# A change to a kernel

A Trainium2 kernel in Tile for eight cores. Each change is traced through the code before it is run; then its result is given, and at the end why.

## The inputs

From the reference program:

~~~python
kernel_name = 'mk_sandwich_d1_jaxref_r8_cbb9bd'
_drawn_inputs = setup_float32
def setup_float32(seed: int=0):
    np.random.seed(seed)
    _w = jnp.asarray
    def _L0_attn_setup():
        import jax, jax.numpy as jnp
        import numpy as np
        B, S, E, H = (2, 256, 512, 32)
        D = E // H
        ROPE_BASE = 10000.0
        MASK_VAL = -66504.0
        def _rope(x, cos, sin):
            x1, x2 = jnp.split(x, 2, axis=-1)
            return jnp.concatenate([x1 * cos - x2 * sin, x2 * cos + x1 * sin], axis=-1)
        key = jax.random.key(0)
        k1, k2, k3, k4, k5 = jax.random.split(key, 5)
        return {'hidden_states': jax.random.normal(k1, (B, S, E), dtype=jnp.float32), 'qkv_w': jax.random.normal(k2, (E, 3 * E), dtype=jnp.float32) * 0.02, 'qkv_b': jax.random.normal(k3, (3 * E,), dtype=jnp.float32) * 0.02, 'out_w': jax.random.normal(k4, (E, E), dtype=jnp.float32) * 0.02, 'out_b': jax.random.normal(k5, (E,), dtype=jnp.float32) * 0.02}
    _L0_attn_in = _L0_attn_setup()
    def _L0_ffn_setup():
        import jax, jax.numpy as jnp
        import numpy as np
        H = 512
        I = 256
        E = 16
        TOPK = 4
        SI = 256
        key = jax.random.key(0)
        ks = jax.random.split(key, 9)
        s = 0.02
        return {'hidden_states': jax.random.normal(ks[0], (2, 256, H), dtype=jnp.float32), 'gate_w': jax.random.normal(ks[1], (E, H), dtype=jnp.float32) * s, 'bias': jnp.zeros((E,), dtype=jnp.float32), 'Wg': jax.random.normal(ks[2], (E, I, H), dtype=jnp.float32) * s, 'Wu': jax.random.normal(ks[3], (E, I, H), dtype=jnp.float32) * s, 'Wd': jax.random.normal(ks[4], (E, H, I), dtype=jnp.float32) * s, 'Sg': jax.random.normal(ks[5], (SI, H), dtype=jnp.float32) * s, 'Su': jax.random.normal(ks[6], (SI, H), dtype=jnp.float32) * s, 'Sd': jax.random.normal(ks[7], (H, SI), dtype=jnp.float32) * s}
    _L0_ffn_in = _L0_ffn_setup()
    _d = {'L0_attn_hidden_states': _L0_attn_in['hidden_states'], 'L0_attn_qkv_w': _L0_attn_in['qkv_w'], 'L0_attn_qkv_b': _L0_attn_in['qkv_b'], 'L0_attn_out_w': _L0_attn_in['out_w'], 'L0_attn_out_b': _L0_attn_in['out_b'], 'L0_ffn_gate_w': _L0_ffn_in['gate_w'], 'L0_ffn_bias': _L0_ffn_in['bias'], 'L0_ffn_Wg': _L0_ffn_in['Wg'], 'L0_ffn_Wu': _L0_ffn_in['Wu'], 'L0_ffn_Wd': _L0_ffn_in['Wd'], 'L0_ffn_Sg': _L0_ffn_in['Sg'], 'L0_ffn_Su': _L0_ffn_in['Su'], 'L0_ffn_Sd': _L0_ffn_in['Sd']}
    _x0 = _d['L0_attn_hidden_states']
    _d['L0_attn_hidden_states'] = jax.random.normal(jax.random.fold_in(jax.random.key(0), 1), (2, 512, 512), dtype=_x0.dtype)
    del _x0
    return _d
def setup_float32(seed=0):
    import zlib
    import numpy as np
    out = dict(_drawn_inputs(seed))
    spreads = {'L0_ffn_bias': (0.0, 0.1)}
    factors = {}
    for name, (base, spread) in spreads.items():
        noise = np.random.default_rng([zlib.crc32(name.encode()), seed]).standard_normal(out[name].shape)
        drawn = base * np.exp(spread * noise) if base else spread * noise
        out[name] = jnp.asarray(drawn.astype(out[name].dtype))
    for name, factor in factors.items():
        out[name] = (out[name] * factor).astype(out[name].dtype)
    return out
def setup_inputs():
    return {k: jnp.asarray(v).astype(jnp.bfloat16) for k, v in setup_float32(0).items()}
~~~

## The kernel

This version passes the check below. Lines that stand in the diff are not repeated here, as marked.

~~~python
import numpy as np
import ml_dtypes
from concourse import mybir
import concourse.bass as bass
AF = mybir.ActivationFunctionType
ALU = mybir.AluOpType
AX = mybir.AxisListType
BF = mybir.dt.bfloat16
F32 = mybir.dt.float32
ALL = ("core_a", "core_b", "hbm")
GROUPS = [list(range(8))]
def input_shard_spec():
    return {
        "L0_ffn_Wg": (ALL, None, None),
        "L0_ffn_Wu": (ALL, None, None),
        "L0_ffn_Wd": (ALL, None, None),
    }
def _consts():
    bf = ml_dtypes.bfloat16
# ... lines 20 to 43 stand in the diff
    x = ins["L0_attn_hidden_states"]
    Wqkv, bqkv = ins["L0_attn_qkv_w"], ins["L0_attn_qkv_b"]
    Wo, bo = ins["L0_attn_out_w"], ins["L0_attn_out_b"]
    gate_w, gbias = ins["L0_ffn_gate_w"], ins["L0_ffn_bias"]
# ... lines 48 to 189 stand in the diff
                    ps = bigt()
                    for u in range(2):
                        r = r0 + 32 * u
                        T.matmul(ps[:, u, 0:n], lhsT=qS[r:r + 32, hb, 128 * i:128 * i + 128], rhs=kF[r:r + 32, hb, 0:n],
                                 start=True, stop=False)
                    for u in range(2):
# ... lines 196 to 293 stand in the diff
            y = smt((64, 512), tag="tok")
# ... lines 295 to 329 stand in the diff
                T.matmul(lg[:], lhsT=hT[:, k, :], rhs=gwT[:, k, :], start=(k == 0), stop=False)
            for k in range(4):
                T.matmul(lg[:], lhsT=lT[:, k, :], rhs=gwT[:, k, :], start=False, stop=(k == 3))
            th = dp.tile([64, 16], F32, name="th")
            A.activation(out=th[:], in_=lg[:], func=AF.Tanh, scale=0.5)
            sg = dp.tile([64, 16], F32, name="sg")
            V.tensor_scalar(out=sg[:], in0=th[:], scalar1=0.5, scalar2=0.5, op0=ALU.mult, op1=ALU.add)
            sc = dp.tile([64, 16], F32, name="sc")
            V.tensor_tensor(out=sc[:], in0=sg[:], in1=gb[:], op=ALU.add)
            m8 = dp.tile([64, 8], F32, name="m8")
            V.max(out=m8[:], in_=sc[:])
            sm4 = dp.tile([64, 1], F32, name="sm4")
            V.reduce_sum(out=sm4[:], in_=m8[:, 0:4], axis=AX.X)
            V.tensor_scalar(out=sm4[:], in0=sm4[:], scalar1=1e-20, scalar2=None, op0=ALU.add)
            ri = dp.tile([64, 1], F32, name="ri")
            V.reciprocal(out=ri[:], in_=sm4[:])
            m4 = dp.tile([64, 8], F32, name="m4")
            V.tensor_copy(out=m4[:, 0:4], in_=m8[:, 0:4])
            V.tensor_copy(out=m4[:, 4:8], in_=m8[:, 0:1].to_broadcast([64, 4]))
            rp = dp.tile([64, 16], F32, name="rp")
            V.match_replace(out=rp[:], in_to_replace=m4[:], in_values=sc[:], imm_value=1e30)
            pk = dp.tile([64, 16], F32, name="pk")
            V.tensor_scalar(out=pk[:], in0=rp[:], scalar1=1e29, scalar2=ri[:, 0:1], op0=ALU.is_ge, op1=ALU.mult)
            cw = dp.tile([64, 16], BF, name="cw")
            V.tensor_tensor(out=cw[:], in0=pk[:], in1=sc[:], op=ALU.mult)
            cp = smt((16, 64), BF, tag="tok")
# ... lines 356 to 425 stand in the diff
                cc.wait_inc(recv, inc, acquire=[fin[:]])
# ... lines 427 to 442 stand in the diff
~~~

## The check

Each version is built for the chip and then run in the instruction-level simulator with its race detector on. The run must end, and the outputs must be finite and agree with the reference within bounds. A version can fail by a data race, a semaphore race, a deadlock, NaN or inf, wrong values, a read of memory that it has not written, or a refusal by the build. The simulator fills memory that was never written with NaN and refuses most reads of bytes that still belong to an earlier tile. Tile gives a tile its slot at its first write; tiles of one tag take their slots in the order in which the code first writes them, while other ready work may be reordered; a deadlock over slots is found when the kernel is built.

## Change 1, to the kernel above

~~~diff
--- before.py
+++ after.py
@@ -20,24 +20,28 @@
     ident = np.eye(128, dtype=np.float32)
     p = np.arange(128)
     mask = np.where(p[None, :] > p[:, None], -66504.0, 0.0)
-    comb = ((p[:, None] // 32 == p[None, :] // 32) & (p[None, :] % 32 < 16)
-            & (p[:, None] % 16 == p[None, :] % 32))
     row0 = np.zeros((128, 128))
     row0[0, :] = 1.0
-    cb = np.concatenate([ident, mask, comb, row0], axis=1).astype(bf)
+    keep = (p[None, :] >= p[:, None]).astype(np.float32)
+    ind = (p[:, None] // 32 == np.arange(4)[None, :]).astype(np.float32)
+    d = p % 32
+    mats = []
+    for hb in range(2):
+        head = 4 * hb + p // 32
+        spread = ((p[:, None] == (16 * head + d)[None, :]) & (d < 16)[None, :]).astype(np.float32)
+        src = np.where(d < 8, 16 * head + d + 8, 16 * head + d - 8)
+        turn = ((p[:, None] == src[None, :]) & (d < 16)[None, :]) * np.where(d < 8, -1.0, 1.0)[None, :]
+        mats += [spread, turn]
+    cb = np.concatenate([ident, mask, row0, keep] + mats + [ind], axis=1).astype(bf)
     half = 8
     inv = (1.0 / np.float32(10000.0) ** (np.arange(half, dtype=np.float32) / np.float32(half))).astype(np.float32)
     ang = np.arange(512, dtype=np.float32)[:, None] * inv[None, :]
     cos, sin = np.cos(ang).T, np.sin(ang).T
-    tab = np.zeros((128, 513), dtype=np.float32)
-    for r in range(128):
-        c = r % 32
-        tab[r, :512] = 0.5 * (cos[c % 8] if c < 16 else sin[c % 8] * (-1.0 if c < 24 else 1.0))
-    tab[:, 512] = np.where(p % 32 == 16, -1.0, 0.0)
-    sel = np.zeros((2, 256))
-    sel[0, :128] = 1.0
-    sel[1, 128:] = 1.0
-    return cb, tab.astype(np.float32), sel.astype(bf)
+    tab = np.zeros((128, 1025), dtype=np.float32)
+    tab[:, 0:512] = 0.5 * cos[p % 8]
+    tab[:, 512:1024] = 0.5 * sin[p % 8]
+    tab[:, 1024] = np.where(p % 32 == 16, -1.0, 0.0)
+    return cb, tab.astype(np.float32)
 def kernel(tc, ins, outs):
     nc = tc.nc
     V, A, P, T = nc.vector, nc.scalar, nc.gpsimd, nc.tensor
@@ -48,142 +52,177 @@
     Wg, Wu, Wd = ins["L0_ffn_Wg"], ins["L0_ffn_Wu"], ins["L0_ffn_Wd"]
     Sg, Su, Sd = ins["L0_ffn_Sg"], ins["L0_ffn_Su"], ins["L0_ffn_Sd"]
     out = outs[0]
-    cb_np, tab_np, sel_np = _consts()
+    cb_np, tab_np = _consts()
     cb_d = nc.inline_tensor(cb_np, name="cbf")
     tab_d = nc.inline_tensor(tab_np, name="tabf")
-    sel_d = nc.inline_tensor(sel_np, name="self")
     pid_s = nc.sync.partition_id()
-    pid_a = nc.scalar.partition_id()
     b4 = nc.sync.snap((pid_s // 4) * 4)
     own = nc.sync.snap(pid_s)
-    hg_a = nc.scalar.snap((pid_a % 4) * 128)
+    hg = nc.sync.snap((pid_s % 4) * 128)
     with tc.sbuf_pool(name="w", bufs=1) as wp, tc.sbuf_pool(name="k", bufs=1) as kp, \
             tc.sbuf_pool(name="d", bufs=2) as dp, tc.psum_pool(name="big", bufs=2) as big, \
-            tc.psum_pool(name="sm", bufs=2) as sm:
+            tc.psum_pool(name="sm", bufs=1) as sm:
         def bigt():
             return big.tile([128, 2, 512], F32, name="bigt")
         def smt(shape=(128, 512), dt=F32, tag="att"):
             return sm.tile(list(shape), dt, name="ps_" + tag, tag=tag, bufs=2 if tag == "att" else 1)
-        cb = wp.tile([128, 512], BF, name="cb")
-        tab = wp.tile([128, 513], F32, name="tab")
-        sel = wp.tile([2, 256], BF, name="sel")
-        xb = wp.tile([128, 4, 512], BF, name="xb")
+        cb = wp.tile([128, 1028], BF, name="cb")
+        tab = wp.tile([128, 1025], F32, name="tab")
+        xx = wp.tile([128, 8, 512], BF, name="xx", tag="rf0")
+        xb, xn = xx[:, 0:4, :], xx[:, 4:8, :]
         wq = wp.tile([128, 4, 3, 128], BF, name="wq")
         bq = wp.tile([1, 3, 128], BF, name="bq")
+        wgu = wp.tile([128, 2, 2, 2, 512], BF, name="wgu", tag="rf1")
+        wgn, wun = wgu[:, 0], wgu[:, 1]
+        wdn = wp.tile([128, 2, 4, 256], BF, name="wdn")
+        wo = wp.tile([128, 4, 512], BF, name="wo")
+        bo_s = wp.tile([128, 512], BF, name="bo_s")
+        xo = wp.tile([64, 2, 512], BF, name="xo")
+        gw = wp.tile([16, 512], BF, name="gw")
+        gb = wp.tile([64, 16], BF, name="gb")
+        sdn = wp.tile([128, 4, 256], BF, name="sdn")
+        nc.scalar.dma_start(out=cb[:], in_=cb_d[:])
+        nc.scalar.dma_start(out=tab[:], in_=tab_d[:])
         xr = x.rearrange("b (q p) e -> p (b q) e", p=128)
         for q in range(4):
             nc.sync.dma_start(out=xb[:, q, :], in_=xr[:, bass.ds(b4 + q, 1), :])
         wr = Wqkv.rearrange("(k p) (s c) -> p k s c", p=128, s=3)
         br = bqkv.rearrange("(o s c) -> o s c", o=1, s=3)
         for s in range(3):
-            nc.scalar.dma_start(out=wq[:, :, s, :], in_=wr[:, :, s, bass.ds(hg_a, 128)])
-        nc.scalar.dma_start(out=bq[:], in_=br[:, :, bass.ds(hg_a, 128)])
-        nc.gpsimd.dma_start(out=cb[:], in_=cb_d[:])
-        nc.gpsimd.dma_start(out=tab[:], in_=tab_d[:])
-        nc.gpsimd.dma_start(out=sel[:], in_=sel_d[:])
-        ident, mask, comb, row0 = cb[:, 0:128], cb[:, 128:256], cb[:, 256:384], cb[:, 384:512]
-        ones = wp.tile([1, 128], BF, name="ones")
-        V.memset(ones[:], 1.0)
-        mh = wp.tile([128, 4], F32, name="mh")
-        V.memset(mh[:], -0.5)
-        wo = wp.tile([128, 4, 512], BF, name="wo")
+            nc.sync.dma_start(out=wq[:, :, s, :], in_=wr[:, :, s, bass.ds(hg, 128)])
+        nc.sync.dma_start(out=bq[:], in_=br[:, :, bass.ds(hg, 128)])
+        for e in range(2):
+            nc.sync.dma_start(out=wgn[:, e], in_=Wg[e].rearrange("(i p) h -> p i h", p=128))
+            nc.sync.dma_start(out=wun[:, e], in_=Wu[e].rearrange("(i p) h -> p i h", p=128))
+            nc.sync.dma_start(out=wdn[:, e], in_=Wd[e].rearrange("(k p) i -> p k i", p=128))
+        V.memset(bo_s[:], 0.0)
         nc.sync.dma_start(out=wo[:], in_=Wo.rearrange("(k p) n -> p k n", p=128))
-        bo_s = wp.tile([128, 512], BF, name="bo_s")
-        P.memset(bo_s[:], 0.0)
         nc.sync.dma_start(out=bo_s[0:1, :], in_=bo.rearrange("(o c) -> o c", o=1))
-        xo = wp.tile([64, 2, 512], BF, name="xo")
         xor = x.rearrange("b (h s j) e -> b j h s e", h=2, s=8)
         for b in range(2):
             for h in range(2):
                 nc.sync.dma_start(out=xo[32 * b:32 * b + 32, h, :], in_=xor[b, :, h, bass.ds(own, 1), :])
-        gw = wp.tile([16, 512], BF, name="gw")
         nc.sync.dma_start(out=gw[:], in_=gate_w[:, :])
-        gb = wp.tile([64, 16], BF, name="gb")
         nc.sync.dma_start(out=gb[:], in_=gbias[:].partition_broadcast(64))
-        wgn = wp.tile([128, 2, 2, 512], BF, name="wgn")
-        wun = wp.tile([128, 2, 2, 512], BF, name="wun")
-        wdn = wp.tile([128, 2, 4, 256], BF, name="wdn")
-        sgn = wp.tile([128, 2, 512], BF, name="sgn")
-        sun = wp.tile([128, 2, 512], BF, name="sun")
-        sdn = wp.tile([128, 4, 256], BF, name="sdn")
-        nc.sync.dma_start(out=wgn[:], in_=Wg.rearrange("e (i p) h -> p e i h", p=128))
-        nc.sync.dma_start(out=wun[:], in_=Wu.rearrange("e (i p) h -> p e i h", p=128))
-        nc.sync.dma_start(out=wdn[:], in_=Wd.rearrange("e (k p) i -> p e k i", p=128))
-        nc.sync.dma_start(out=sgn[:], in_=Sg.rearrange("(i p) h -> p i h", p=128))
-        nc.sync.dma_start(out=sun[:], in_=Su.rearrange("(i p) h -> p i h", p=128))
         nc.sync.dma_start(out=sdn[:], in_=Sd.rearrange("(k p) i -> p k i", p=128))
-        def ln_stats(src_list, n, name):
-            p = src_list[0].shape[0]
-            st = kp.tile([p, n, 6], F32, name=name + "_st")
-            mv = kp.tile([p, n, 2], F32, name=name + "_mv")
-            ve = kp.tile([p, n], F32, name=name + "_ve")
-            rs = kp.tile([p, n], F32, name=name + "_rs")
-            for i, s in enumerate(src_list):
-                V.bn_stats(out=st[:, i, :], in_=s)
-                V.bn_aggr(out=mv[:, i, :], in_=st[:, i, :])
-            V.tensor_scalar(out=ve[:], in0=mv[:, :, 1], scalar1=1e-5, scalar2=None, op0=ALU.add)
-            P.tensor_tensor(out=rs[:], in0=ve[:], in1=mh[:p, :n], op=ALU.pow)
+        ident, mask, row0, keep = (cb[:, 128 * i:128 * i + 128] for i in range(4))
+        spread = (cb[:, 512:640], cb[:, 768:896])
+        turn = (cb[:, 640:768], cb[:, 896:1024])
+        ind = cb[:, 1024:1028]
+        ones = wp.tile([1, 128], BF, name="ones")
+        V.memset(ones[:], 1.0)
+        mh = wp.tile([128, 1], F32, name="mh")
+        V.memset(mh[:], -0.5)
+        warm = wp.tile([128, 512], BF, name="warm", tag="cwb0")
+        V.memset(warm[:], 0.0)
+        wps = smt(tag="tok")
+        for _ in range(12):
+            T.matmul(wps[:], lhsT=warm[:, 0:128], rhs=warm[:], start=True, stop=True)
+        def ln_stats(src, name):
+            p = src.shape[0]
+            st = kp.tile([p, 6], F32, name=name + "_st")
+            mv = kp.tile([p, 2], F32, name=name + "_mv")
+            rs = kp.tile([p, 1], F32, name=name + "_rs")
+            ve = kp.tile([p, 1], F32, name=name + "_ve")
+            V.bn_stats(out=st[:], in_=src)
+            V.bn_aggr(out=mv[:], in_=st[:])
+            V.tensor_scalar(out=ve[:], in0=mv[:, 1:2], scalar1=1e-5, scalar2=None, op0=ALU.add)
+            P.tensor_tensor(out=rs[:], in0=ve[:], in1=mh[:p, :], op=ALU.pow)
             return mv, rs
-        xn = wp.tile([128, 4, 512], BF, name="xn")
-        xnT = wp.tile([128, 4, 512], BF, name="xnT")
-        for qq in range(2):
-            mv, rs = ln_stats([xb[:, 2 * qq + i, :] for i in range(2)], 2, f"ln1_{qq}")
-            for i in range(2):
-                q = 2 * qq + i
-                V.tensor_scalar(out=xn[:, q, :], in0=xb[:, q, :], scalar1=mv[:, i, 0:1], scalar2=rs[:, i:i + 1],
-                                op0=ALU.subtract, op1=ALU.mult)
-                tp = smt((128, 4, 128), BF)
-                for e in range(4):
-                    T.transpose(tp[:, e, :], xn[:, q, 128 * e:128 * e + 128], ident)
-                A.copy(out=xnT[:, :, 128 * q:128 * q + 128], in_=tp[:])
-        w2 = wp.tile([128, 4, 2, 8, 32], BF, name="w2")
-        b2 = wp.tile([1, 2, 8, 32], BF, name="b2")
+        xnT = wp.tile([128, 4, 512], BF, name="xnT", tag="r2")
+        stats = [ln_stats(xb[:, q, :], f"ln1_{q}") for q in range(4)]
+        for q in range(4):
+            mv, rs = stats[q]
+            V.tensor_scalar(out=xn[:, q, :], in0=xb[:, q, :], scalar1=mv[:, 0:1], scalar2=rs[:, 0:1],
+                            op0=ALU.subtract, op1=ALU.mult)
+            tp = smt((128, 4, 128), BF)
+            for e in range(4):
+                T.transpose(tp[:, e, :], xn[:, q, 128 * e:128 * e + 128], ident)
+            A.copy(out=xnT[:, :, 128 * q:128 * q + 128], in_=tp[:])
+        bc = wp.tile([128, 2], F32, name="bc")
+        bps = smt((128, 130), tag="tok")
         for s in range(2):
-            for (w_, d_) in ((wq[:, :, s, :].rearrange("p k (h c) -> p k h c", c=16), w2[:, :, s]),
-                             (bq[:, s:s + 1, :].rearrange("p k (h c) -> p k h c", c=16), b2[:, s:s + 1])):
-                eng = V
-                eng.tensor_copy(out=d_[:, :, :, 0:16], in_=w_)
-                eng.tensor_copy(out=d_[:, :, :, 24:32], in_=w_[:, :, :, 0:8])
-                eng.tensor_copy(out=d_[:, :, :, 16:24], in_=w_[:, :, :, 8:16])
-        bc = wp.tile([128, 4], F32, name="bc")
-        bps = smt((128, 132))
-        for s in range(2):
-            for hb in range(2):
-                T.matmul(bps[:, 2 * s + hb:2 * s + hb + 1], lhsT=b2[:, s, 4 * hb:4 * hb + 4, :].rearrange("p h c -> p (h c)"),
-                         rhs=ones[:, 0:1], start=True, stop=True)
-        T.matmul(bps[:, 4:132], lhsT=ones[:], rhs=bq[:, 2, :], start=True, stop=True)
-        V.tensor_copy(out=bc[:], in_=bps[:, 0:4])
+            T.matmul(bps[:, s:s + 1], lhsT=bq[:, s, :], rhs=ones[:, 0:1], start=True, stop=True)
+        T.matmul(bps[:, 2:130], lhsT=ones[:], rhs=bq[:, 2, :], start=True, stop=True)
+        V.tensor_copy(out=bc[:], in_=bps[:, 0:2])
         bvb = wp.tile([128, 128], F32, name="bvb")
-        V.tensor_copy(out=bvb[:], in_=bps[:, 4:132])
+        V.tensor_copy(out=bvb[:], in_=bps[:, 2:130])
         qS = wp.tile([128, 2, 512], BF, name="qS")
-        qF = wp.tile([128, 2, 512], BF, name="qF")
         kF = wp.tile([128, 2, 512], BF, name="kF")
         vE = wp.tile([128, 4, 8, 17], BF, name="vE")
         V.memset(vE[:], 1.0)
-        for hb in range(2):
-            for s in range(2):
-                ps = bigt()
-                for k in range(4):
-                    T.matmul(ps[:, 0, :], lhsT=w2[:, k, s, 4 * hb:4 * hb + 4, :].rearrange("p h c -> p (h c)"),
-                             rhs=xnT[:, k, :], start=(k == 0), stop=(k == 3))
-                pr = dp.tile([128, 512], BF, name="pr")
-                V.scalar_tensor_tensor(out=pr[:], in0=ps[:, 0, :], scalar=bc[:, 2 * s + hb:2 * s + hb + 1], in1=tab[:, 0:512],
+        ab = wp.tile([128, 2, 2], F32, name="ab")
+        for s in (1, 0):
+            ps = smt()
+            for k in range(4):
+                T.matmul(ps[:], lhsT=wq[:, k, s, :], rhs=xnT[:, k, :], start=(k == 0), stop=(k == 3))
+            pc = dp.tile([128, 2, 512], BF, name="pc", tag="pc")
+            for c in range(2):
+                V.scalar_tensor_tensor(out=pc[:, c, :], in0=ps[:], scalar=bc[:, s:s + 1], in1=tab[:, 512 * c:512 * c + 512],
                                        op0=ALU.add, op1=ALU.mult)
-                T.matmul(ps[:, 1, :], lhsT=comb, rhs=pr[:], start=True, stop=True)
+            rp = bigt()
+            for hb in range(2):
+                T.matmul(rp[:, hb, :], lhsT=spread[hb], rhs=pc[:, 0, :], start=True, stop=False)
+                T.matmul(rp[:, hb, :], lhsT=turn[hb], rhs=pc[:, 1, :], start=False, stop=True)
                 if s == 0:
-                    A.copy(out=qS[:, hb, :], in_=ps[:, 1, :])
+                    A.copy(out=qS[:, hb, :], in_=rp[:, hb, :])
                 else:
-                    A.activation(out=kF[:, hb, :], in_=ps[:, 1, :], func=AF.Identity, bias=tab[:, 512:513], scale=1.0)
+                    A.activation(out=kF[:, hb, :], in_=rp[:, hb, :], func=AF.Identity, bias=tab[:, 1024:1025], scale=1.0)
         for t in range(4):
             ps = smt()
             for k in range(4):
                 T.matmul(ps[:, 0:128], lhsT=xnT[:, k, 128 * t:128 * t + 128], rhs=wq[:, k, 2, :], start=(k == 0), stop=(k == 3))
             V.tensor_tensor(out=vE[:, t, :, 0:16], in0=ps[:, 0:128].rearrange("p (h c) -> p h c", c=16),
                             in1=bvb[:].rearrange("p (h c) -> p h c", c=16), op=ALU.add)
-        mx = wp.tile([128, 4, 256], BF, name="mx")
-        P.memset(mx[:], 0.0)
         def attention(hf):
-            for i in (2 * hf, 2 * hf + 1):
+            cx = dp.tile([128, 2, 8, 16], BF, name=f"cx{hf}", bufs=1)
+            for pr in range(4):
+                hb, r0 = pr // 2, 64 * (pr % 2)
+                q1 = 256 * hf + 256
+                tiles = [[(2 * hf, 0, 256 * hf), (2 * hf + 1, 256, 256 * hf + 128)]]
+                if hf:
+                    tiles.insert(0, [(0, 0, 256), (1, 256, 256)])
+                pts = {}
+                for ti, blocks in enumerate(tiles):
+                    w = blocks[-1][1] + q1 - blocks[-1][2]
+                    ps = bigt()
+                    for j, c, q0 in blocks:
+                        for u in range(2):
+                            r = r0 + 32 * u
+                            T.matmul(ps[:, u, c:c + q1 - q0], lhsT=kF[r:r + 32, hb, 128 * j:128 * j + 128],
+                                     rhs=qS[r:r + 32, hb, q0:q1], start=True, stop=True)
+                    diag = blocks[0][0] == 2 * hf
+                    pt = dp.tile([128, 2, 512], BF, name="ptd" if diag else "pto")
+                    A.activation(out=pt[:, :, 0:w], in_=ps[:, :, 0:w], func=AF.Exp)
+                    for j, c, q0 in blocks:
+                        pts[j] = (pt, c, q0)
+                    if diag:
+                        for u in range(2):
+                            dg = pt[:, u, :].rearrange("p (a c) -> p a c", c=256)[:, :, 0:128]
+                            V.scalar_tensor_tensor(out=dg, in0=dg, scalar=3e38,
+                                                   in1=keep.unsqueeze(1).to_broadcast([128, 2, 128]), op0=ALU.min, op1=ALU.mult)
+                pv = smt((128, 2, 2, 17))
+                for u in range(2):
+                    for i in range(2):
+                        nj = 2 * hf + i + 1
+                        for j in range(nj):
+                            pt, c, q0 = pts[j]
+                            c += 256 * hf + 128 * i - q0
+                            T.matmul(pv[:, i, u, :], lhsT=pt[:, u, c:c + 128], rhs=vE[:, j, 2 * pr + u, :],
+                                     start=(j == 0), stop=(j == nj - 1))
+                rc = dp.tile([128, 2, 2], F32, name="rc")
+                V.reciprocal(out=rc[:], in_=pv[:, :, :, 16])
+                V.tensor_tensor(out=cx[:, :, 2 * pr:2 * pr + 2, :], in0=pv[:, :, :, 0:16],
+                                in1=rc[:].unsqueeze(3).to_broadcast([128, 2, 2, 16]), op=ALU.mult)
+            cps = smt((128, 2, 128), BF)
+            for i in range(2):
+                T.transpose(cps[:, i, :], cx[:, i, :, :].rearrange("p h c -> p (h c)"), ident)
+            V.tensor_copy(out=cT[hf][:], in_=cps[:].rearrange("p i (s c) -> p (i s) c", c=32))
+        cT = [wp.tile([128, 8, 32], BF, name=f"cT{h}") for h in range(2)]
+        def subtract_max():
+            mx = wp.tile([128, 4, 256], BF, name="mx", tag="wq")
+            V.memset(mx[:], 0.0)
+            for i in range(4):
                 n = 128 * (i + 1)
                 for pr in range(4):
                     hb, r0 = pr // 2, 64 * (pr % 2)
@@ -196,98 +235,65 @@
                         T.matmul(ps[:, u, 128 * i:n], lhsT=ident, rhs=mask, start=False, stop=True)
                     c0 = 64 * pr + 16
                     V.tensor_reduce(out=mx[:, i, c0:c0 + 33:32], in_=ps[:, :, 0:n], axis=AX.X, op=ALU.max)
-            pm = smt((128, 2, 256))
+            pm = bigt()
             for hb in range(2):
-                for i in range(2):
-                    T.matmul(pm[:, hb, 128 * i:128 * i + 128], lhsT=mx[:, 2 * hf + i, 128 * hb:128 * hb + 128], rhs=ident,
+                for i in range(4):
+                    T.matmul(pm[:, hb, 128 * i:128 * i + 128], lhsT=mx[:, i, 128 * hb:128 * hb + 128], rhs=ident,
                              start=True, stop=True)
-            qs = slice(256 * hf, 256 * hf + 256)
-            V.tensor_tensor(out=qF[:, :, qs], in0=pm[:], in1=qS[:, :, qs], op=ALU.add)
-            pv = smt((128, 2, 8, 17))
-            for pr in range(4):
-                hb, r0 = pr // 2, 64 * (pr % 2)
-                grp = []
-                for g in range(hf + 1):
-                    diag = g == hf
-                    w = 384 if diag else 512
-                    ps = bigt()
-                    for u in range(2):
-                        r = r0 + 32 * u
-                        for jj in range(2):
-                            j = 2 * g + jj
-                            q0 = 256 * hf + (128 if diag and jj else 0)
-                            q1 = 256 * hf + 256
-                            T.matmul(ps[:, u, 256 * jj:256 * jj + q1 - q0], lhsT=kF[r:r + 32, hb, 128 * j:128 * j + 128],
-                                     rhs=qF[r:r + 32, hb, q0:q1], start=True, stop=True)
-                    pt = dp.tile([128, 2, 512], BF, name=f"pt{g}", bufs=3)
-                    A.activation(out=pt[:, :, 0:w], in_=ps[:, :, 0:w], func=AF.Exp)
-                    if diag:
-                        for u in range(2):
-                            dg = pt[:, u, :].rearrange("p (a c) -> p a c", c=256)[:, :, 0:128]
-                            P.affine_select(out=dg, in_=dg, pattern=[[0, 2], [1, 128]], compare_op=ALU.is_ge, fill=0.0,
-                                            base=0, channel_multiplier=-1)
-                    grp.append(pt)
-                for u in range(2):
-                    h = 2 * pr + u
-                    for i in range(2):
-                        nj = 2 * hf + i + 1
-                        for j in range(nj):
-                            g, jj = j // 2, j % 2
-                            c = 256 * jj + 128 * i
-                            if g == hf and jj == 1:
-                                c = 256
-                            T.matmul(pv[:, i, h, :], lhsT=grp[g][:, u, c:c + 128], rhs=vE[:, j, h, :],
-                                     start=(j == 0), stop=(j == nj - 1))
-            rc = dp.tile([128, 2, 8], F32, name="rc")
-            V.reciprocal(out=rc[:], in_=pv[:, :, :, 16])
-            cx = dp.tile([128, 2, 8, 16], BF, name="cx")
-            V.tensor_tensor(out=cx[:], in0=pv[:, :, :, 0:16], in1=rc[:].unsqueeze(3).to_broadcast([128, 2, 8, 16]), op=ALU.mult)
-            cps = smt((128, 2, 128), BF)
-            for i in range(2):
-                T.transpose(cps[:, i, :], cx[:, i, :, :].rearrange("p h c -> p (h c)"), ident)
-            cT = dp.tile([128, 8, 32], BF, name="cT")
-            V.tensor_copy(out=cT[:], in_=cps[:].rearrange("p i (s c) -> p (i s) c", c=32))
+            V.tensor_tensor(out=qS[:], in0=pm[:], in1=qS[:], op=ALU.add)
+        def send(hf):
             cr = wp.tile([128, 8, 32], BF, name=f"cr{hf}")
             with tc.collective(replica_groups=GROUPS, shared_outs=[cr[:]], sems=1, stream=f"c{hf}") as cc:
                 (recv,) = cc.sems
-                inc = cc.remote_dma_broadcast_einops(cr[:], cT[:], remote_sem=recv, rearrange="R p S c -> S p R c")
+                inc = cc.remote_dma_broadcast_einops(cr[:], cT[hf][:], remote_sem=recv, rearrange="R p S c -> S p R c")
                 cc.wait_inc(recv, inc, acquire=[cr[:]])
-            return cr
+            return cr, cc.triggers[-1]
         gwT = wp.tile([128, 4, 16], BF, name="gwT")
-        wgT = wp.tile([128, 2, 2, 4, 128], BF, name="wgT")
-        wuT = wp.tile([128, 2, 2, 4, 128], BF, name="wuT")
-        wdT = wp.tile([128, 2, 2, 512], BF, name="wdT")
         sgT = wp.tile([128, 2, 4, 128], BF, name="sgT")
         suT = wp.tile([128, 2, 4, 128], BF, name="suT")
         sdT = wp.tile([128, 2, 512], BF, name="sdT")
-        def prep_gate():
-            tp = smt((128, 4, 16), BF, tag="prep")
-            for k in range(4):
-                T.transpose(tp[:, k, :], gw[:, 128 * k:128 * k + 128], ident[0:16, 0:16])
-            V.tensor_copy(out=gwT[:], in_=tp[:])
         cnt = [0]
         def tr4(dst, srcs):
-            tp = smt((128, 4, 128), BF, tag="prep")
+            tp = smt((128, 4, 128), BF, tag="att")
             for k in range(4):
                 T.transpose(tp[:, k, :], srcs[k], ident)
             eng = V.tensor_copy if cnt[0] % 2 else A.copy
             cnt[0] += 1
             eng(out=dst, in_=tp[:])
-        def prep_shared():
+        def prep_rest():
+            sgu = wp.tile([128, 2, 2, 512], BF, name="sgu", tag="r2")
+            sgn, sun = sgu[:, 0], sgu[:, 1]
+            nc.sync.dma_start(out=sgn, in_=Sg.rearrange("(i p) h -> p i h", p=128))
+            nc.sync.dma_start(out=sun, in_=Su.rearrange("(i p) h -> p i h", p=128))
+            tp = smt((128, 4, 16), BF, tag="att")
+            for k in range(4):
+                T.transpose(tp[:, k, :], gw[:, 128 * k:128 * k + 128], ident[0:16, 0:16])
+            V.tensor_copy(out=gwT[:], in_=tp[:])
             for (n, t_) in ((sgn, sgT), (sun, suT)):
                 for ib in range(2):
                     tr4(t_[:, ib, :, :], [n[:, ib, 128 * k:128 * k + 128] for k in range(4)])
             for ib in range(2):
                 tr4(sdT[:, ib, :].rearrange("p (k c) -> p k c", c=128), [sdn[:, k, 128 * ib:128 * ib + 128] for k in range(4)])
-        def prep_experts():
-            for e in range(2):
-                for (n, t_) in ((wgn, wgT), (wun, wuT)):
-                    for ib in range(2):
-                        tr4(t_[:, e, ib, :, :], [n[:, e, ib, 128 * k:128 * k + 128] for k in range(4)])
-            for e in range(2):
-                for ib in range(2):
-                    tr4(wdT[:, e, ib, :].rearrange("p (k c) -> p k c", c=128),
-                        [wdn[:, e, k, 128 * ib:128 * ib + 128] for k in range(4)])
+        WA = {}
+        units = [(e, nm, ib) for e in range(2) for nm in "gud" for ib in range(2)]
+        mine = {}
+        def prep_unit(n):
+            e, nm, ib = units[n]
+            m = wp.tile([128, 512], BF, name=f"m{nm}{e}{ib}")
+            src = {"g": wgn, "u": wun, "d": wdn}[nm]
+            if nm == "d":
+                srcs = [src[:, e, k, 128 * ib:128 * ib + 128] for k in range(4)]
+            else:
+                srcs = [src[:, e, ib, 128 * k:128 * k + 128] for k in range(4)]
+            tr4(m[:].rearrange("p (k c) -> p k c", c=128), srcs)
+            mine[units[n]] = m
+        def gather_unit(n):
+            every = wp.tile([128, 8, 512], BF, name="all%d%s%d" % units[n])
+            with tc.collective(replica_groups=GROUPS, shared_outs=[every[:]], sems=1, stream=f"w{n % 4}") as cc:
+                (recv,) = cc.sems
+                inc = cc.remote_dma_broadcast_einops(every[:], mine[units[n]][:], remote_sem=recv, repeat="R p c -> S p R c")
+                cc.wait_inc(recv, inc, acquire=[every[:]])
+            WA[units[n]] = every
         def tokens(hf, cr):
             cg = dp.tile([128, 4, 2, 32], BF, name="cg")
             V.tensor_copy(out=cg[:].rearrange("p k b c -> p b k c"), in_=cr[:].rearrange("p (b k) c -> p b k c", b=2))
@@ -295,35 +301,30 @@
             T.matmul(y[:], lhsT=row0[:, 0:64], rhs=bo_s[:], start=True, stop=False)
             for k in range(4):
                 T.matmul(y[:], lhsT=cg[:, k, :, :].rearrange("p b c -> p (b c)"), rhs=wo[:, k, :], start=False, stop=(k == 3))
-            mv, rs = ln_stats([y[:]], 1, f"lna{hf}")
-            xs = kp.tile([64, 512], F32, name=f"xs_{hf}")
+            mv, rs = ln_stats(y[:], f"lna{hf}")
+            xs = kp.tile([64, 512], F32, name="xs", bufs=2)
             V.scalar_tensor_tensor(out=xs[:], in0=y[:], scalar=rs[:, 0:1], in1=xo[:, hf, :], op0=ALU.mult, op1=ALU.add)
-            mv2, rs2 = ln_stats([xs[:]], 1, f"lnb{hf}")
-            hh = dp.tile([64, 512], BF, name="hh")
-            V.tensor_scalar(out=hh[:], in0=xs[:], scalar1=mv2[:, 0, 0:1], scalar2=rs2[:, 0:1], op0=ALU.subtract, op1=ALU.mult)
+            mv2, rs2 = ln_stats(xs[:], f"lnb{hf}")
+            hh = dp.tile([64, 512], BF, name="hh", tag="hh")
+            V.tensor_scalar(out=hh[:], in0=xs[:], scalar1=mv2[:, 0:1], scalar2=rs2[:, 0:1], op0=ALU.subtract, op1=ALU.mult)
             hp = smt((128, 4, 64), BF, tag="tok")
             for k in range(4):
                 T.transpose(hp[:, k, :], hh[:, 128 * k:128 * k + 128], ident[0:64, 0:64])
             hT = kp.tile([128, 4, 64], BF, name=f"hT{hf}")
             V.tensor_copy(out=hT[:], in_=hp[:])
-            hA = wp.tile([128, 8, 4, 64], BF, name=f"hA{hf}")
-            with tc.collective(replica_groups=GROUPS, shared_outs=[hA[:]], sems=1, stream=f"h{hf}") as cc:
-                (recv,) = cc.sems
-                inc = cc.remote_dma_broadcast_einops(hA[:], hT[:], remote_sem=recv, repeat="R p k c -> S p R k c")
-                cc.wait_inc(recv, inc, acquire=[hA[:]])
             nb = dp.tile([64, 2], F32, name="nb")
-            V.scalar_tensor_tensor(out=nb[:, 0:1], in0=mv2[:, 0, 0:1], scalar=-1.0, in1=rs2[:], op0=ALU.mult, op1=ALU.mult)
-            V.scalar_tensor_tensor(out=nb[:, 1:2], in0=mv[:, 0, 0:1], scalar=-1.0, in1=rs[:], op0=ALU.mult, op1=ALU.mult)
-            h2 = dp.tile([64, 512], F32, name="h2")
+            V.scalar_tensor_tensor(out=nb[:, 0:1], in0=mv2[:, 0:1], scalar=-1.0, in1=rs2[:], op0=ALU.mult, op1=ALU.mult)
+            V.scalar_tensor_tensor(out=nb[:, 1:2], in0=mv[:, 0:1], scalar=-1.0, in1=rs[:], op0=ALU.mult, op1=ALU.mult)
+            h2 = dp.tile([64, 512], F32, name="h2", tag="pc")
             A.activation(out=h2[:], in_=xs[:], func=AF.Identity, scale=rs2[:, 0:1], bias=nb[:, 0:1])
-            hl = dp.tile([64, 512], BF, name="hl")
+            hl = dp.tile([64, 512], BF, name="hl", bufs=1)
             P.tensor_tensor(out=hl[:], in0=h2[:], in1=hh[:], op=ALU.subtract)
             x1 = kp.tile([64, 512], F32, name=f"x1_{hf}")
             A.activation(out=x1[:], in_=xs[:], func=AF.Identity, bias=nb[:, 1:2], scale=1.0)
             lp = smt((128, 4, 64), BF, tag="tok")
             for k in range(4):
                 T.transpose(lp[:, k, :], hl[:, 128 * k:128 * k + 128], ident[0:64, 0:64])
-            lT = dp.tile([128, 4, 64], BF, name="lT")
+            lT = dp.tile([128, 4, 64], BF, name="lT", bufs=1)
             A.copy(out=lT[:], in_=lp[:])
             lg = smt((64, 16), tag="tok")
             for k in range(4):
@@ -356,70 +357,64 @@
             T.transpose(cp[:], cw[:], ident[0:64, 0:64])
             cwT = dp.tile([16, 64], BF, name="cwT")
             V.tensor_copy(out=cwT[:], in_=cp[:])
-            cwR = wp.tile([2, 8, 64], BF, name=f"cwR{hf}")
-            with tc.collective(replica_groups=GROUPS, shared_outs=[cwR[:]], sems=1, stream=f"g{hf}") as cc:
-                (recv,) = cc.sems
-                inc = cc.remote_dma_broadcast_einops(cwR[:], cwT[:], remote_sem=recv, rearrange="R (S a) c -> S a R c")
-                cc.wait_inc(recv, inc, acquire=[cwR[:]])
-            return x1, hT, hA, cwR
-        def shared(hf, hT):
+            cwb = wp.tile([128, 8, 2, 64], BF, name=f"cwb{hf}", tag=f"cwb{hf}")
+            for q in range(2):
+                ps = smt((128, 8, 64), tag="tok")
+                for e in range(8):
+                    ex = 8 * q + e
+                    T.matmul(ps[:, e, :], lhsT=cb[0:16, ex:ex + 1].to_broadcast([16, 128]), rhs=cwT[:], start=True, stop=True)
+                (A.copy if q else V.tensor_copy)(out=cwb[:, 4 * q:4 * q + 4].rearrange("p r a c -> p (r a) c"), in_=ps[:])
+            return x1, hT, cwb
+        def moe(hf, hT, cwb):
+            ps = bigt()
+            for gu, wT in ((0, sgT), (1, suT)):
+                for ib in range(2):
+                    for k in range(4):
+                        T.matmul(ps[:, gu, 64 * ib:64 * ib + 64], lhsT=wT[:, ib, k, :], rhs=hT[:, k, :],
+                                 start=(k == 0), stop=(k == 3))
+            sls = dp.tile([128, 128], F32, name="sls", bufs=1)
+            A.activation(out=sls[:], in_=ps[:, 0, 0:128], func=AF.Silu)
             zs = kp.tile([128, 2, 64], BF, name=f"zs{hf}")
-            ps = smt((128, 2, 2, 64), tag="prep")
+            V.tensor_tensor(out=zs[:].rearrange("p i c -> p (i c)"), in0=ps[:, 1, 0:128], in1=sls[:], op=ALU.mult)
+            f = smt(tag="f")
             for ib in range(2):
-                for gu, wT in ((0, sgT), (1, suT)):
-                    for k in range(4):
-                        T.matmul(ps[:, gu, ib, :], lhsT=wT[:, ib, k, :], rhs=hT[:, k, :], start=(k == 0), stop=(k == 3))
-            sl = dp.tile([128, 2, 64], F32, name="sl")
-            A.activation(out=sl[:], in_=ps[:, 0, :, :], func=AF.Silu)
-            V.tensor_tensor(out=zs[:], in0=ps[:, 1, :, :], in1=sl[:], op=ALU.mult)
-            return zs
-        def moe(hf, hA, cwR):
-            cwb = kp.tile([128, 2, 512], BF, name=f"cwb{hf}")
-            for e in range(2):
-                ps = smt()
-                T.matmul(ps[:], lhsT=sel[:, 128 * e:128 * e + 128], rhs=cwR[:].rearrange("p r c -> p (r c)"), start=True, stop=True)
-                A.copy(out=cwb[:, e, :], in_=ps[:])
-            z = kp.tile([128, 2, 2, 512], BF, name=f"z{hf}")
-            for e in range(2):
-                for ib in range(2):
+                T.matmul(f[0:64, :], lhsT=zs[:, ib, :], rhs=sdT[:, ib, :], start=(ib == 0), stop=False)
+            for a in range(2):
+                for g in range(2):
                     ps = bigt()
-                    for gu, wT in ((0, wgT), (1, wuT)):
-                        for k in range(4):
-                            T.matmul(ps[:, gu, :], lhsT=wT[:, e, ib, k, :], rhs=hA[:, :, k, :], start=(k == 0), stop=(k == 3))
+                    for gu in range(2):
+                        for e in range(4):
+                            for ib in range(2):
+                                w_ = WA[a, "gu"[gu], ib]
+                                c = 128 * e + 64 * ib
+                                for k in range(4):
+                                    T.matmul(ps[:, gu, c:c + 64], lhsT=w_[:, 4 * g + e, 128 * k:128 * k + 128], rhs=hT[:, k, :],
+                                             start=(k == 0), stop=(k == 3))
                     sl = dp.tile([128, 512], BF, name="slb")
                     A.activation(out=sl[:], in_=ps[:, 0, :], func=AF.Silu)
                     t = dp.tile([128, 512], BF, name="tb")
                     V.tensor_tensor(out=t[:], in0=ps[:, 1, :], in1=sl[:], op=ALU.mult)
-                    V.tensor_tensor(out=z[:, e, ib, :].rearrange("p (t r c) -> p r t c", t=4, r=8),
-                                    in0=t[:].rearrange("p (r t c) -> p r t c", r=8, t=4),
-                                    in1=cwb[:, e, :].rearrange("p (r t c) -> p r t c", r=8, t=4), op=ALU.mult)
-            po = kp.tile([128, 4, 512], BF, name=f"po{hf}")
-            for t in range(4):
-                ps = smt()
-                first = True
-                for e in range(2):
-                    for ib in range(2):
-                        T.matmul(ps[:], lhsT=z[:, e, ib, 128 * t:128 * t + 128], rhs=wdT[:, e, ib, :], start=first, stop=(e == 1 and ib == 1))
-                        first = False
-                (A.copy if t % 2 else V.tensor_copy)(out=po[:, t, :], in_=ps[:])
-            pa = wp.tile([64, 8, 512], BF, name=f"pa{hf}")
-            with tc.collective(replica_groups=GROUPS, shared_outs=[pa[:]], sems=1, stream=f"p{hf}") as cc:
-                (recv,) = cc.sems
-                inc = cc.remote_dma_broadcast_einops(pa[:], po[:], remote_sem=recv, rearrange="R (S p) t c -> S (t p) R c")
-                cc.wait_inc(recv, inc, acquire=[pa[:]])
-            return pa
-        def final(hf, pa, zs, x1):
-            f = smt((64, 512), tag="tok")
-            for ib in range(2):
-                T.matmul(f[:], lhsT=zs[:, ib, :], rhs=sdT[:, ib, :], start=(ib == 0), stop=False)
-            for r in range(8):
-                T.matmul(f[:], lhsT=ident[0:64, 0:64], rhs=pa[:, r, :], start=False, stop=(r == 7))
-            mv, rs = ln_stats([f[:]], 1, f"lnc{hf}")
-            t = dp.tile([64, 512], F32, name="tt")
-            V.tensor_scalar(out=t[:], in0=f[:], scalar1=mv[:, 0, 0:1], scalar2=rs[:, 0:1], op0=ALU.subtract, op1=ALU.mult)
-            x2 = dp.tile([64, 512], BF, name="x2")
-            V.tensor_tensor(out=x2[:], in0=t[:], in1=x1[:], op=ALU.add)
-            fin = wp.tile([64, 8, 512], BF, name=f"fin{hf}")
+                    z = dp.tile([128, 4, 2, 64], BF, name="z")
+                    V.tensor_tensor(out=z[:], in0=t[:].rearrange("p (e i c) -> p e i c", e=4, i=2),
+                                    in1=cwb[:, 4 * g:4 * g + 4, a, :].unsqueeze(2).to_broadcast([128, 4, 2, 64]), op=ALU.mult)
+                    for ep in range(2):
+                        for ib in range(2):
+                            for o_ in range(2):
+                                e = 2 * ep + o_
+                                T.matmul(f[64 * o_:64 * o_ + 64, :], lhsT=z[:, e, ib, :], rhs=WA[a, "d", ib][:, 4 * g + e, :],
+                                         start=(o_ == 1 and a == 0 and g == 0 and ep == 0 and ib == 0),
+                                         stop=(a == 1 and g == 1 and ep == 1 and ib == 1))
+            return f
+        def final(hf, f, x1):
+            fo = dp.tile([64, 512], F32, name="fo", tag="pc")
+            A.copy(out=fo[:], in_=f[64:128, :])
+            fs = dp.tile([64, 512], F32, name="fs", tag="pc")
+            V.tensor_tensor(out=fs[:], in0=f[0:64, :], in1=fo[:], op=ALU.add)
+            mv, rs = ln_stats(fs[:], f"lnc{hf}")
+            V.tensor_scalar(out=fs[:], in0=fs[:], scalar1=mv[:, 0:1], scalar2=rs[:, 0:1], op0=ALU.subtract, op1=ALU.mult)
+            x2 = dp.tile([64, 512], BF, name="x2", tag="hh")
+            V.tensor_tensor(out=x2[:], in0=fs[:], in1=x1[:], op=ALU.add)
+            fin = wp.tile([64, 8, 512], BF, name=f"fin{hf}", tag=f"rf{hf}")
             with tc.collective(replica_groups=GROUPS, shared_outs=[fin[:]], sems=1, stream=f"f{hf}") as cc:
                 (recv,) = cc.sems
                 inc = cc.remote_dma_broadcast_einops(fin[:], x2[:], remote_sem=recv, repeat="R p c -> S p R c")
@@ -427,16 +422,41 @@
             o = out.rearrange("b (h r j) e -> b h j r e", h=2, r=8)
             for b in range(2):
                 (nc.sync if b else nc.scalar).dma_start(out=o[b, hf], in_=fin[32 * b:32 * b + 32, :, :])
-        prep_gate()
-        cr0 = attention(0)
+        for n in range(8):
+            prep_unit(n)
+            gather_unit(n)
+        attention(0)
+        for s, t_ in ((1, kF), (0, qS)):
+            for hb in range(2):
+                V.tensor_reduce(out=ab[:, s, hb:hb + 1], in_=t_[:, hb, :], axis=AX.X, op=ALU.max, apply_absolute_value=True)
+        pb = wp.tile([128, 2], BF, name="pb")
+        V.tensor_tensor(out=pb[:], in0=ab[:, 0, :], in1=ab[:, 1, :], op=ALU.mult)
+        bnd = smt((1, 8), tag="tok")
+        for hb in range(2):
+            T.matmul(bnd[:, 4 * hb:4 * hb + 4], lhsT=pb[:, hb:hb + 1], rhs=ind, start=True, stop=True)
+        okh = wp.tile([1, 8], F32, name="okh")
+        V.tensor_scalar(out=okh[:], in0=bnd[:], scalar1=60.0, scalar2=None, op0=ALU.is_le)
+        oki = wp.tile([1, 1], mybir.dt.int32, name="oki")
+        V.tensor_reduce(out=oki[:], in_=okh[:], axis=AX.X, op=ALU.min)
+        ok = nc.values_load(oki[:, 0:1], min_val=0, max_val=1)
+        with tc.If(ok == 0):
+            subtract_max()
+            attention(0)
+        cr0, trig0 = send(0)
         t0 = tokens(0, cr0)
-        cr1 = attention(1)
-        prep_experts()
-        prep_shared()
+        attention(1)
+        for n in range(8, 12):
+            prep_unit(n)
+        with tc.issue_after(trig0.ins):
+            for n in range(8, 10):
+                gather_unit(n)
+        prep_rest()
+        cr1, trig1 = send(1)
+        with tc.issue_after(trig1.ins):
+            for n in range(10, 12):
+                gather_unit(n)
         t1 = tokens(1, cr1)
-        zs0 = shared(0, t0[1])
-        pa0 = moe(0, t0[2], t0[3])
-        zs1 = shared(1, t1[1])
-        pa1 = moe(1, t1[2], t1[3])
-        final(0, pa0, zs0, t0[0])
-        final(1, pa1, zs1, t1[0])
+        f0 = moe(0, t0[1], t0[2])
+        final(0, f0, t0[0])
+        f1 = moe(1, t1[1], t1[2])
+        final(1, f1, t1[0])
~~~

### Trace

1. Hunks in order.
   - `_consts`: `cb` becomes 1028 columns and `tab` 1025; `sel` goes.
   - Setup: `xx` (tag `rf0`), `wgu` (`rf1`), `xnT` (`r2`) and `warm` (`cwb0`) share slots with later tiles. `sm` has tags `att` (2), `tok` (1) and `f` (1).
   - RoPE now uses `spread`/`turn` on `pc`.
   - Attention drops the maximum; `subtract_max` runs under `tc.If(ok == 0)`.
   - Expert weights are gathered (12 tiles `all…`, streams `w0..w3`) instead of activations. `hA`, `cwR` and `pa` go.
   - `moe` accumulates both halves of `f`; `final` adds them.

2. PSUM banks. `bigt` is [128,2,512] F32, 4 KiB, two banks; times 2 gives 4. `att` takes 2, `tok` 1, `f` 1. The total is 8 of 8.

3. Constant columns. `ident`, `mask`, `row0`, `keep` fill 0 to 511. `mats` is spread0, turn0, spread1, turn1 at 512, 640, 768, 896, and `ind` is 1024:1028. The slices `cb[:, 512:640], cb[:, 768:896]` and `cb[:, 640:768], cb[:, 896:1024]` agree.

4. Is RoPE still right? Row p of `ps` is channel 16·head+d, so `cos[p % 8]` is the right angle. Output m has d = m%32. For d<8, `turn` takes row 16·head+d+8 with −1; for d in 8..15, row −8 with +1. Columns d≥16 are zero, so row 16 of `qS` is 0 and row 16 of `kF` is −1 from `tab[:, 1024:1025]`. Two factors of 0.5 give 1/4 = 1/√16. Head 4·hb+p//32 equals 2·pr+u at r0+32u.

5. Attention indices.
   - hf=0: blocks (0,0,0),(1,256,128), w=384. For i=1, j=0 the column is 128; for j=1, 256+128−128=256.
   - hf=1: `pto` has w=512; the diagonal tile has (2,0,256),(3,256,384). j=3, i=1 gives 256, and j=1, i=1 gives 384.
   - `dg` covers columns 0:128 and 256:384, all written by the exp up to w. `keep` is 1 for query ≥ key.
   - The unwritten 384:512 is never read.

   The two 32-row tiles of u write different banks, `ps[:, u, …]`, so the row-tile collision named in the Trainium skill's PSUM page is avoided here.

6. Can exp overflow without the maximum? q has standard deviation near √512·0.02≈0.45, so its halved maximum is near 0.8, and likewise k. Sixteen products sum to about 10, under 60. `ok` is then 1 and the If body is skipped. If taken, `mx` under tag `wq` waits for the last reader of `wq`, the V loop written earlier; `pm` adds the maximum into row 16 of `qS`, and `attention(0)` rewrites `cT[0]` before `send(0)`. The bound is written first: `ab` by four reductions, `pb`, `bnd`, `okh`, `oki`. The reduction into int32 is a min of 0/1 values, not an accumulation.

7. Routing weights. `cb[0:16, ex:ex+1].to_broadcast([16, 128])` as stationary selects row ex of `cwT` on all 128 partitions. ex=8q+e goes to r=4q+e//2, a=e%2, matching the two experts per core in shard order. A zero column step lies inside the range the Trainium skill's TensorE page gives for weight loads.

8. Expert products. For `g`/`u`, `m` holds [h, i] per k, so `w_[:, 4*g+e, 128k:…]` against `hT[:, k, :]` contracts h. For `d`, `m` holds [i, h], used as rhs of 512 columns. First trip a=0, g=0: c runs 0, 64, …, 448; each group of four finishes before the next start. Clearing bits does not erase finished data. The last trip, a=1, g=1, reads rank 7.

9. Do the two halves of `f` destroy each other? The shared expert starts `f[0:64]` with `start=(ib == 0)`, clearing quadrants 0 and 1. `start=(o_ == 1 and a == 0 …)` first touches `f[64:128]`, clearing quadrants 2 and 3 only. The Trainium skill's PSUM page gives the zero region as bank × quadrants written, so the open group in `f[0:64]` keeps its bits. Both contract 128 rows, hence one row tile.

10. Final. `A.copy(out=fo[:], in_=f[64:128, :])` precedes `fs` through `fo`, so ACT and DVE do not overlap on the bank. The add has one PSUM operand. Values returned as (x1, hT, cwb) are consumed in those positions.

11. Slot cycles. `tok` order: wps, bps, bnd, then per half y, hp, lp, lg, cp and two broadcast tiles; each is read out before the next needs it. `pc`, 2 slots: pc, pc, h2, h2, fo, fs, fo, fs; each pair's readers depend on nothing later. `hh`: hh0, hh1, x2, x2, likewise. `f1` follows `final(0, …)`. `r2`: `sgu` waits for V projections already written. `rf1`: `fin1` follows `prep_unit(11)`. No cycle appears.

12. SBUF, padded to 32 B per partition.
    - w pool: tiles before the gathered ones, with 96 for `pb`, `okh`, `oki`, come to 63456; `m…` 12·1024=12288; `all…` 12·8192=98304. Sum 174048.
    - k pool: xs 4096, x1 4096, hT 1024, zs 512, statistics 1280: 11008.
    - d pool: pc 4096, cx 1024, pt 8192, cg 1024, hh 2048, hl 1024, lT 512, slb/tb/z 6144, sls 512, cwT 256, small 1088: 25920.

    Total 210976 against 208 KiB = 212992, so 2016 B remain. Any hidden allocation by a collective cannot be formed from the code.

13. Collectives. Could streams `w0..w3`, each used three times, mix increments? Each gather opens its own context with `(recv,) = cc.sems` and waits for its own `inc`. How a stream reuses semaphores is unprinted; nothing shown makes one wait meet another's increments. All cores trace the same order, and `issue_after(trig0.ins)` points backwards, so no cross-core cycle is visible. Slots such as `rf0` become remote destinations, with `shared_outs` naming them; their local users finished before `x2` exists.

14. Weighing: indices, banks and flags agree throughout. The riskiest new access is the interleaved accumulation in `f`, closed by its quadrant-separated starts; the tight space and the repeated streams remain as residual risks. The forecast is a pass.

Verdict before the run: it passes the check (chance of passing: 75 in 100).

### Result

The version read memory that it had not written, or went out of bounds.

~~~text
concourse.bass_interp.WorkerFailure: Worker process crashed during simulation: 1 (exit code 1), 2 (exit code 1), 3 (exit code 1), 4 (exit code 1), 5 (exit code 1), 6 (exit code 1), 7 (exit code 1)
Worker 1 raised RuntimeError: Attempt to read data for sbuf tensor gwT_299 (id: 49) accessed memory that's uninitialized
(The other workers' errors are in this exception's `raised`, and on stderr.)
~~~

## Trying a fix

The message of worker 1 says that `gwT_299` in SBUF was read uninitialized. The only writer of `gwT` is `V.tensor_copy(out=gwT[:], in_=tp[:])` in `prep_rest`. Its readers are the `lg` matmuls in `tokens`, with `rhs=gwT[:, k, :]`. The new tail calls `t0 = tokens(0, cr0)` first and `prep_rest()` only after `attention(1)` and `prep_unit(8)` to `prep_unit(11)`, so the first reads precede the write in program order, and Tile has no earlier write to make them wait for. Change 1 removed the early `prep_gate()` call and folded its body into `prep_rest`. A repair must write `gwT` before `tokens(0, cr0)`. Splitting off just the gate part leaves the shared-expert work late; `sgT`, `suT` and `sdT` are first read in `moe`, after `prep_rest()`, so they need no move.

~~~diff
--- before.py
+++ after.py
@@ -261,4 +261,9 @@
             cnt[0] += 1
             eng(out=dst, in_=tp[:])
+        def prep_gate():
+            tp = smt((128, 4, 16), BF, tag="att")
+            for k in range(4):
+                T.transpose(tp[:, k, :], gw[:, 128 * k:128 * k + 128], ident[0:16, 0:16])
+            V.tensor_copy(out=gwT[:], in_=tp[:])
         def prep_rest():
             sgu = wp.tile([128, 2, 2, 512], BF, name="sgu", tag="r2")
@@ -266,8 +271,4 @@
             nc.sync.dma_start(out=sgn, in_=Sg.rearrange("(i p) h -> p i h", p=128))
             nc.sync.dma_start(out=sun, in_=Su.rearrange("(i p) h -> p i h", p=128))
-            tp = smt((128, 4, 16), BF, tag="att")
-            for k in range(4):
-                T.transpose(tp[:, k, :], gw[:, 128 * k:128 * k + 128], ident[0:16, 0:16])
-            V.tensor_copy(out=gwT[:], in_=tp[:])
             for (n, t_) in ((sgn, sgT), (sun, suT)):
                 for ib in range(2):
@@ -426,4 +427,5 @@
             prep_unit(n)
             gather_unit(n)
+        prep_gate()
         attention(0)
         for s, t_ in ((1, kF), (0, qS)):
~~~

`gwT` is now written before `attention(0)`, hence before both calls of `tokens`, and Tile makes the `lg` matmuls wait for the copy. No tile is added, so the SBUF and PSUM totals stand. The `att` tile is read out by one copy and depends only on `gw`, `ident` and earlier tiles, so no slot cycle arises. The remaining risk is a fault in `moe`, `final` or the late gathers on streams `w0` to `w3`, which the early stop may have hidden. Chance of passing: 77 in 100.

The patched version passed the check.

The run confirms that `gwT` was the only fault the check found, and that the late gathers, `moe` and `final` pass; the patched version was not run on a chip. It is a cure: the write now precedes its reads, and only the gate transposes leave the late `prep_rest()`. Calling the whole of `prep_rest()` before `tokens(0, cr0)` would also supply the write, but would move the shared-expert work forward with it.

## Why change 1 failed

Tile derives order from the accesses as traced: a read waits for writes traced before it, while a write traced later can only follow the read, as a write after a read. The rule rests on the failing message and on the passing run with the write moved up. Before the change, `prep_gate()` stood first in the call order, ahead of `attention(0)` and both calls of `tokens`.

On hardware the result would be wrong too: the gate logits of half 0 would be formed from whatever SBUF held (inferred, not run).

The trace in hindsight. No step visited `gwT`. Step 1 omits the removal of the `prep_gate()` call and the move of its body into `prep_rest`. Step 7 checks the routing weights only from `cwT` onward, step 10 checks the positions of the values that `tokens` returns, and step 11 checks its slots; none asks where its inputs are written. It was assumed that whatever `tokens` reads had been prepared. Asking who writes `gwT` before the first `lg` matmul would have shown the fault, since both the call order and the write stand in the printed hunks.

Step 6 counts rightly: the test sums 32 rows per head, but `qS` is 0 in row 16 and in the other spare rows, so sixteen products remain; its "about 10" is an estimate that the runs do not print. The `tok` order in step 11 agrees with the code, but its claim that each of these tiles is read out is false for `wps`: the warm-up matmuls write it and nothing reads it, so the next tile waits only for those matmuls, and no cycle follows. Step 13 is loose where it says that each gather waits for its own `inc`: `cc.wait_inc` only declares the count, and this core's later accesses of the acquired buffer wait for it; this bears on nothing here. The patched version adds no SBUF tile and passed, so the tiles of step 12 do fit, though no message confirms its exact total. The same pass bears out the starts of step 9 and the repeated streams of step 13 in the simulator.

To carry over. When a change moves a preparation step into another function or later in the call order, look up for each tile it writes the first reader in traced order, because Tile does not make a read wait for a write traced after it.
